# A change to a kernel

A Trainium2 kernel in raw Bass. Each change is traced through the code before it is run; then its result is given, and at the end why.

## The inputs

From the reference program:

~~~python
kernel_name = 'mk_xattn_ffn_d4_seqx_r8_1b00a1'
~~~

The reference program's inputs, by name, type and shape:

~~~text
x: float32 [32, 56, 128]
ctx_1024: float32 [32, 1500, 128]
mask_BxS2_ik0: int32 [32, 1500]
mask_BxS2_bk0: bool [32, 1500]
L0_xattn_Wq: float32 [128, 128]
L0_xattn_bq: float32 [128]
L0_xattn_Wk: float32 [128, 128]
L0_xattn_bk: float32 [128]
L0_ffn_gate_w: float32 [8, 128]
L0_ffn_gate_b: float32 [8]
L0_ffn_w1: float32 [8, 512, 128]
L0_ffn_b1: float32 [8, 512]
L0_ffn_w2: float32 [8, 128, 512]
L0_ffn_b2: float32 [8, 128]
L1_xattn_Wq: float32 [128, 128]
L1_xattn_bq: float32 [128]
L1_xattn_Wk: float32 [128, 128]
L1_xattn_bk: float32 [128]
L1_xattn_Wv: float32 [128, 128]
L1_xattn_bv: float32 [128]
L1_xattn_Wo: float32 [128, 128]
L1_xattn_bo: float32 [128]
L1_ffn_gate_w: float32 [128, 8]
L1_ffn_gate_b: float32 [8]
L1_ffn_w1: float32 [8, 128, 512]
L1_ffn_b1: float32 [8, 512]
L1_ffn_w2: float32 [8, 512, 128]
L1_ffn_b2: float32 [8, 128]
L2_xattn_w_q: float32 [128, 128]
L2_xattn_w_k: float32 [128, 128]
L2_xattn_w_v: float32 [128, 128]
L2_xattn_w_o: float32 [128, 128]
L2_ffn_w1: float32 [128, 512]
L2_ffn_b1: float32 [512]
L2_ffn_w2: float32 [512, 128]
L2_ffn_b2: float32 [128]
L3_xattn_ln_x_w: float32 [128]
L3_xattn_ln_x_b: float32 [128]
L3_xattn_ln_l_w: float32 [128]
L3_xattn_ln_l_b: float32 [128]
L3_xattn_Wq: float32 [128, 512]
L3_xattn_Wkv: float32 [128, 1024]
L3_xattn_q_scale: float32 [64]
L3_xattn_k_scale: float32 [64]
L3_xattn_Wo: float32 [512, 128]
L3_xattn_ln_o_w: float32 [128]
L3_xattn_ln_o_b: float32 [128]
L3_ffn_gate_w: float32 [2, 128]
L3_ffn_w1: float32 [2, 128, 512]
L3_ffn_b1: float32 [2, 512]
L3_ffn_w2: float32 [2, 512, 128]
L3_ffn_b2: float32 [2, 128]
L3_ffn_sw1: float32 [128, 512]
L3_ffn_sb1: float32 [512]
L3_ffn_sw2: float32 [512, 128]
L3_ffn_sb2: float32 [128]
~~~

## The kernel

This version passes the check below. Parts that the changes do not touch are left out, as marked.

~~~python
from contextlib import ExitStack
import concourse.bass as bass
from concourse import mybir
F32 = mybir.dt.float32
F32R = mybir.dt.float32r
I32 = mybir.dt.int32
ALU = mybir.AluOpType
ACT = mybir.ActivationFunctionType
AX = mybir.AxisListType
B, SQ, D = 32, 56, 128
SK = 1500
KT = 12
KP = SK // KT
TOK = B * SQ
NCH = 4
CH = TOK // NCH
NKC = 3
KC = SK // NKC
E, HID = 8, 512
HT = HID // D
TT = TOK // D
H16, DK = 16, 8
NG, HG = 2, 8
GF = HG * DK
GC = HG * SQ
HQ = H16 * SQ
RW = 2 * SQ
RT = HQ // RW
H8, DH = 8, 64
HQ3 = H8 * SQ
LN_EPS, L2_EPS = 1e-5, 1e-12
MAGIC = 12582912.0
MASKED = -1e9
# ... lines 34 to 40 stand in the diff
def one_ahead(eng, first, step, last):
    first(0, 0, 0)
    step(0, 0, 0)
    step(1, 1, 0)
    with eng.Fori(1, B // 2 - 1) as j:
        step(j * 2, 0, j)
        step(j * 2 + 1, 1, j)
    step(B - 2, 0, B // 2 - 1)
    last(B - 1, 1, B // 2 - 1)
# ... lines 50 to 53 left out
def wait(eng, sem, value):
    if not isinstance(value, int) or value > 0:
        eng.wait_ge(sem, value)
def plain(eng, s):
    eng.wait_ge(s.x_loaded, 16)
def start_at_one(nc, sems):
    with nc.Block() as block:
        @block.sync
        def _(sp):
            for sem in sems:
                sp.sem_inc(sem, 1)
def clear(nc, sems):
    with nc.Block() as block:
        @block.gpsimd
        def _(pool):
            for sem in sems:
                pool.sem_clear(sem)
def batch_of(b):
    return bass.ds(b * SQ, SQ)
def setup(nc, s, a):
    zeroed, consts_made = s.zeroed, s.consts_made
    with nc.Block() as block:
        @block.sync
        def _(sp):
            sp.dma_start(s.x_T[:, :], a["x_T"]).then_inc(s.x_loaded, 16)
            sp.wait_ge(s.x_loaded, 16)
        @block.gpsimd
        def _(pool):
            nc.gpsimd.memset(s.ident[:, :], 0.0).then_inc(zeroed, 1)
            pool.wait_ge(zeroed, 1)
            nc.gpsimd.affine_select(out=s.ident[:, :], in_=s.ident[:, :], compare_op=ALU.not_equal, fill=1.0,
                                    base=0, pattern=[[-1, D]], channel_multiplier=1).then_inc(consts_made, 1)
        @block.vector
        def _(dve):
            nc.vector.memset(s.ones[:, :], 1.0).then_inc(consts_made, 1)
            nc.vector.memset(s.average[:, :], 1.0 / D).then_inc(consts_made, 1)
            nc.vector.memset(s.eps[:, :], LN_EPS).then_inc(consts_made, 1)
            nc.vector.memset(s.eps_squared[:, :], LN_EPS * LN_EPS).then_inc(consts_made, 1)
def layer_norm(nc, s, name, src, dst, weight=None, bias=None, add_to=None, on_sync=None, on_pool=None,
# ... lines 93 to 97 left out
    tiles = [list(range(4 * c, min(4 * c + 4, TT))) for c in range(NCH)]
    def cols(t, c):
# ... lines 100 to 104 left out
        block = ctx.enter_context(nc.Block())
# ... lines 106 to 109 left out
            def _(sp):
                on_sync(sp)
        if on_pool is not None:
            @block.gpsimd
            def _(pool):
                on_pool(pool)
# ... lines 116 to 168 left out
        def _(pe):
            n = 0
            for i, (dst, w, src, bias, scale) in enumerate(pairs):
                if i:
                    pe.wait_ge(s.product_taken, n0 + n)
                for c in range(NCH):
                    nc.tensor.matmul(s.ps[0:w.shape[1], n % 8, 0:CH], w, src[:, c * CH:(c + 1) * CH],
                                     start=True, stop=True).then_inc(s.product_made, 1)
                    n += 1
# ... lines 178 to 187 left out
def load(nc, s, pairs):
    s.loads += len(pairs)
    with nc.Block() as block:
        @block.sync
        def _(sp):
            for dst, src in pairs:
                sp.dma_start(dst, src).then_inc(s.loaded, 16)
            sp.wait_ge(s.loaded, 16 * s.loads)
def attention_one_head(nc, s, a, norm):
# ... lines 197 to 199 left out
    with ExitStack() as ctx:
        def sb(name, shape, dt=F32):
            return ctx.enter_context(nc.sbuf_tensor(f"a0_{name}", shape, dt))
        sems = []
        def sem(name):
            sems.append(ctx.enter_context(nc.semaphore(f"a0_{name}")))
            return sems[-1]
# ... lines 207 to 211 left out
        chunk_max, row_max, shift = sb("chunk_max", [D, NKC]), sb("row_max", [D, 1]), sb("shift", [D, 1])
# ... lines 213 to 216 left out
        weights_loaded, padded, q_made, q_taken, qk_made, qk_taken, qbk_made, qbk_taken = (
            sem(n) for n in ("weights_loaded", "padded", "q_made", "q_taken", "qk_made", "qk_taken", "qbk_made",
                             "qbk_taken"))
# ... lines 220 to 223 left out
        probs_turned, turned_taken, mixed, scaled, out_turned, added, stats_made = (
# ... lines 225 to 234 left out
            def _(sp):
                for dst, src in ((wq[:, :], "L0_WqT"), (wk[:, :], "L0_Wk"), (bias[:, 0:1], "L0_bq"),
                                 (bias[:, 1:2], "L0_bk")):
                    sp.dma_start(dst, a[src]).then_inc(weights_loaded, 16)
                for b in range(2):
                    load_T(sp, b)
            @block.gpsimd
            def _(pool):
                nc.gpsimd.memset(q_pad[:, :, :], 0.0).then_inc(padded, 1)
        norm()
        batches = ExitStack()
        block = batches.enter_context(nc.Block())
# ... lines 247 to 261 left out
        def _(pe):
# ... lines 263 to 301 left out
            def mix(j):
# ... lines 303 to 307 left out
                for t in range(KT):
                    if t % TG == 0:
                        pe.wait_ge(turned_taken, j * NKC + t // TG + 1)
                    for u in range(2):
                        mm = nc.tensor.matmul(s.ps[QP * u:QP * u + QP, 6, 0:D], probs_T[:, t, QP * u:QP * u + QP],
                                              ctx_N[(2 * j + u) % NB][:, t, :], start=(t == 0), stop=(t == KT - 1),
                                              skip_group_check=True)
# ... lines 315 to 350 left out
        def _(dve):
            dve.wait_ge(weights_loaded, 64)
            dve.wait_ge(padded, 1)
            for c in range(NCH):
                dve.wait_ge(q_made, c + 1)
                nc.vector.tensor_scalar(q_pad[:, 8 * c:8 * c + 8, 0:SQ],
                                        s.ps[:, c, 0:CH].rearrange("d (b q) -> d b q", q=SQ), bias[:, 0:1], 1.0 / 32,
                                        ALU.add, ALU.mult).then_inc(q_taken, 1)
            dve.wait_ge(qbk_made, 1)
            nc.vector.tensor_copy(qbk[:, :], s.ps[:, 0, 0:PAIRS]).then_inc(qbk_taken, 1)
            def shifts(j):
# ... lines 362 to 366 left out
                nc.vector.tensor_reduce(row_max[:, :], chunk_max[:, :], AX.X, ALU.max, negate=True).then_inc(maxed, 1)
# ... lines 368 to 374 left out
            def scale(j):
# ... lines 376 to 379 left out
                nc.vector.tensor_scalar(out[:, :], s.ps[:, 6, 0:D], inv[:, 0:1], None, ALU.mult).then_inc(scaled, 1)
            def invert(j):
                dve.wait_ge(probs_made, j * NKC + NKC)
                nc.vector.tensor_reduce(row_sum[:, :], chunk_sum[:, :], AX.X, ALU.add).then_inc(summed, 1)
# ... lines 384 to 386 left out
                nc.vector.reciprocal(inv[:, :], row_sum[:, :]).then_inc(inverted, 1)
            def add(j):
                dve.wait_ge(out_turned, j + 1)
                cols = s.x_T[:, j * 2 * SQ:(j + 1) * 2 * SQ].rearrange("d (u q) -> d u q", u=2)
                nc.vector.tensor_tensor(cols, cols, s.ps[:, 7, 0:D].rearrange("d (u q) -> d u q", u=2)[:, :, 0:SQ],
                                        ALU.add).then_inc(added, 1)
# ... lines 393 to 400 left out
                    take_stats(2 * j - 1)
                    scale(j - 1)
                if j < PAIRS:
                    invert(j)
                if j:
                    add(j - 1)
                if j < PAIRS:
                    take_stats(2 * j)
# ... lines 409 to 414 stand in the diff
        sems = []
# ... lines 416 to 476 stand in the diff
                def chain(ins):
# ... lines 478 to 499 stand in the diff
                    chain(nc.vector.scalar_tensor_tensor(logits[:, :, :], won[:, :, :], -1e38, logits[:, :, :],
# ... lines 501 to 587 stand in the diff
    GR, GC4 = HPG * DK, HPG * SQ
    KQ = 3 * GR
    SHIFT = KQ + (2 if masked else 0)
    KS = SHIFT + 2
    NQ, NKB, NPR, GT = 3, 3, 6, 3
    PAIRS, SINGLES = RT, RT // 2
    ROWS = PAIRS + SINGLES
    PIECES = 12
    before_scores = [("rows", 1, 0), ("rows", 1, 1)]
    step_items = [[("rows", 1, n)] for n in range(2, ROWS)] + [[], []]
    step_items[1].append(("values", 1, 0))
    step_items[3].append(("values", 1, 1))
# ... lines 600 to 602 left out
    def of_batch(b, items):
        return [(kind, b + ahead, n) for kind, ahead, n in items if 0 <= b + ahead < B]
    prologue = [("keys", 0, n) for n in range(2)] + [("values", 0, n) for n in range(2)]
# ... lines 606 to 613 left out
    place = {item: k for k, item in enumerate(scratch)}
    made = {item: k + 1 for k, item in enumerate(scratch)}
# ... lines 616 to 635 left out
    with ExitStack() as ctx:
        def sb(name, shape, dt=F32, on=ctx):
            return on.enter_context(nc.sbuf_tensor(f"{layer}a_{name}", shape, dt))
        sems = []
        def sem(name):
            sems.append(ctx.enter_context(nc.semaphore(f"{layer}a_{name}")))
            return sems[-1]
# ... lines 643 to 648 left out
        q_dram = nc.dram_tensor(f"{layer}_q", [3, D, TOK], F32, kind="Internal").ap()
        valid = s.xn
        if masked:
            neg_dram = nc.dram_tensor(f"{layer}_neg", [B, 2, SK], F32, kind="Internal").ap()
            valid_dram = nc.dram_tensor(f"{layer}_valid", [B, SK], F32, kind="Internal").ap()
# ... lines 654 to 670 left out
        ones_set, products, scratch_dve, scratch_act = (
            sem(n) for n in ("ones_set", "products", "scratch_dve", "scratch_act"))
# ... lines 673 to 679 left out
        weights_loaded, mask_loaded, quads_loaded, zeroed, cut, prep, q_product, q_made, q_split = (
            sem(n) for n in ("weights_loaded", "mask_loaded", "quads_loaded", "zeroed", "cut", "prep", "q_product",
                             "q_made", "q_split"))
# ... lines 683 to 686 left out
        def load_first(sp):
# ... lines 688 to 703 left out
        def set_first(pool):
# ... lines 705 to 711 left out
            nc.gpsimd.affine_select(out=head_mask[:, :], in_=head_mask[:, :], compare_op=ALU.is_ge, fill=0.0,
                                    base=0, pattern=[[-DK, H16]], channel_multiplier=1).then_inc(cut, 1)
            pool.wait_ge(cut, 1)
            nc.gpsimd.affine_select(out=head_mask[:, :], in_=head_mask[:, :], compare_op=ALU.is_ge, fill=0.0,
                                    base=DK - 1, pattern=[[DK, H16]], channel_multiplier=-1).then_inc(cut, 1)
# ... lines 717 to 725 left out
        norm(on_sync=load_first, on_pool=set_first, squares=heads_out[:, 3, :])
        batches = ExitStack()
        block = batches.enter_context(nc.Block())
        @block.sync
        def _(sp):
# ... lines 731 to 770 left out
            def store_terms(first, chunks):
                sp.wait_ge(q_split, first + chunks)
                cols = slice(first * CH, (first + chunks) * CH)
# ... lines 774 to 1101 left out
def output_projection(nc, s, name, heads_out, wo_quad, bv_quad, bias):
    with ExitStack() as ctx:
        biased, product_made, added = (ctx.enter_context(nc.semaphore(f"{name}_{n}"))
                                       for n in ("biased", "product_made", "added"))
        blocks = ExitStack()
        block = blocks.enter_context(nc.Block())
        @block.tensor
        def _(pe):
            for c in range(NCH):
                pe.wait_ge(biased, c + 1)
                for g in range(4):
                    mm = nc.tensor.matmul(s.ps[:, c, 0:CH], wo_quad[:, g, :], heads_out[:, g, c * CH:(c + 1) * CH],
                                          start=(g == 0), stop=(g == 3))
                mm.then_inc(product_made, 1)
        @block.gpsimd
        def _(pool):
            for c in range(NCH):
                cols = heads_out[:, :, c * CH:(c + 1) * CH]
                nc.gpsimd.tensor_tensor(cols, cols, bcast(bv_quad[:, :], CH, 2), ALU.add).then_inc(biased, 1)
        @block.vector
        def _(dve):
            for c in range(NCH):
                dve.wait_ge(product_made, c + 1)
                nc.vector.scalar_tensor_tensor(s.x_T[:, c * CH:(c + 1) * CH], s.ps[:, c, 0:CH], bias,
                                               s.x_T[:, c * CH:(c + 1) * CH], ALU.add, ALU.add).then_inc(added, 1)
# ... lines 1127 to 1130 left out
        def sb(name, shape, dt=F32):
            return ctx.enter_context(nc.sbuf_tensor(f"q2_{name}", shape, dt))
        def sem(name):
            return ctx.enter_context(nc.semaphore(f"q2_{name}"))
        w1, w2, b1, b2 = sb("w1", [D, HID]), sb("w2", [D, HT, D]), sb("b1", [D, HT]), sb("b2", [D, 1])
# ... lines 1136 to 1139 left out
        weights, ready, hidden_made, scaled, cut, ends, sloped, joined, out_made = (
            sem(n) for n in ("weights", "ready", "hidden_made", "scaled", "cut", "ends", "sloped", "joined", "out_made"))
# ... lines 1142 to 1147 left out
        norm(on_sync=load_weights)
        block = ctx.enter_context(nc.Block())
# ... lines 1150 to 1190 left out
        def _(pool):
            for c in range(NCH):
                y0_c, y1_c, rest = y0[c % 2], y1[c % 2], clamped[c % 2]
                pool.wait_ge(ends, c * 2 + 2)
                nc.gpsimd.tensor_tensor(y1_c[:, :, :], y1_c[:, :, :], y0_c[:, :, :], ALU.subtract).then_inc(sloped, 1)
                pool.wait_ge(sloped, c * 2 + 1)
                pool.wait_ge(cut, c * CUTS + 5)
                nc.gpsimd.tensor_tensor(y1_c[:, :, :], y1_c[:, :, :], rest[:, :, :], ALU.mult).then_inc(sloped, 1)
# ... lines 1199 to 1253 left out
        def sb(name, shape, dt=F32):
            return ctx.enter_context(nc.sbuf_tensor(f"r3_{name}", shape, dt))
        def sem(name):
            return ctx.enter_context(nc.semaphore(f"r3_{name}"))
        w1, w2, b1, b2 = sb("w1", [D, NE, HID]), sb("w2", [D, NE * HT, D]), sb("b1", [D, NE * HT]), sb("b2", [D, NE])
        gate, gates = sb("gate", [D, 2]), sb("gates", [D, 2, D])
        bias = sb("bias", [D, 1])
        second = sb("second", [D, CH])
        routed_x = sb("routed_x", [D, 2, CH])
        hidden = sb("hidden", [D, 4, CH])
# ... lines 1264 to 1267 left out
        ready, gates_made, second_taken, route, hidden_made, hidden_taken, out_made, out_taken = (
            sem(n) for n in ("ready", "gates_made", "second_taken", "route", "hidden_made", "hidden_taken",
                             "out_made", "out_taken"))
        start_at_one(nc, [route, second_taken, out_taken, hidden_taken, out_made, hidden_made])
        NT = NE * HT
        block = ctx.enter_context(nc.Block())
# ... lines 1274 to 1334 left out
def attention_latents(nc, s, a):
    with ExitStack() as ctx:
        def sb(name, shape, dt=F32):
            return ctx.enter_context(nc.sbuf_tensor(f"l3_{name}", shape, dt))
        def sem(name):
            return ctx.enter_context(nc.semaphore(f"l3_{name}"))
# ... lines 1341 to 1354 left out
        loaded, columns_loaded, weights_loaded, others_loaded = (
            sem(n) for n in ("loaded", "columns_loaded", "weights_loaded", "others_loaded"))
        bias_made, bias_taken, rounded, rests = sem("bias_made"), sem("bias_taken"), sem("rounded"), sem("rests")
# ... lines 1358 to 1404 left out
                def _(pool):
                    for n, (whole, hi, lo) in enumerate(((wk, wk_hi, wk_lo), (latents, lat_hi, lat_lo))):
                        pool.wait_ge(rounded, n + 1)
                        nc.gpsimd.tensor_tensor(lo[:, :], whole[:, :], hi[:, :].bitcast(F32), ALU.subtract)\
                            .then_inc(rests, 1)
# ... lines 1410 to 1535 left out
        T = KT + 1
        NG = KT // 4
        LEAD = 4
        loop_space = ExitStack()
        def space(name, shape, dt=F32):
            return loop_space.enter_context(nc.sbuf_tensor(f"l3_{name}", shape, dt))
# ... lines 1542 to 1547 left out
        norms = space("norms", [KP, T, H8])
# ... lines 1549 to 1551 left out
        S = [space(f"S{u}", [KP, T, HQ3]) for u in range(2)]
# ... lines 1553 to 1578 left out
        block = batches.enter_context(nc.Block())
        @block.sync
        def _(sp):
            for b in range(1, B):
                sp.wait_ge(z_made, b)
                load_rows(sp, b)
# ... lines 1585 to 1848 left out
        def _(dve):
# ... lines 1850 to 1866 left out
            def scale_scores(b, i):
# ... lines 1868 to 1875 left out
                if t < KT:
                    ins = nc.vector.scalar_tensor_tensor(*heads_of, neg_cols[:, b, t:t + 1], factors, ALU.add, ALU.mult)
                else:
                    ins = nc.vector.tensor_tensor(*heads_of, factors, ALU.mult)
# ... lines 1880 to 1931 left out
            nc.vector.memset(norms[:, :, :], 1.0).then_inc(init, 1)
            dve.wait_ge(init, 1)
            center_latents(0)
            for b in range(-1, B):
# ... lines 1936 to 1962 left out
                elif b >= 1:
# ... lines 1964 to 1970 left out
        layer_norm(nc, s, "l3o", latents, s.xn, affine[:, 4:5], affine[:, 5:6], add_to=s.x_T)
def build(nc, a, out_T):
    with ExitStack() as ctx:
        def sb(name, shape, dt=F32):
            return ctx.enter_context(nc.sbuf_tensor(name, shape, dt))
        def sem(name):
            return ctx.enter_context(nc.semaphore(name))
        s = Shared()
        s.ps = ctx.enter_context(nc.psum_tensor("ps", [D, 8, 512], F32))
        s.x_T, s.xn, s.ident, s.ones = sb("x_T", [D, TOK]), sb("xn", [D, TOK]), sb("ident", [D, D]), sb("ones", [D, D])
        s.average, s.eps, s.eps_squared = sb("average", [D, D]), sb("eps", [D, 1]), sb("eps_squared", [D, 1])
        s.ctx_stats = sb("ctx_stats", [KP, B, KT, 6])
        s.means_made, s.centred, s.squared, s.vars_made, s.std_made, s.inverted, s.spread_made, s.scaled = (
            sem(n) for n in ("means_made", "centred", "squared", "vars_made", "std_made", "inverted", "spread_made",
                             "scaled"))
# ... lines 1986 to 1991 stand in the diff
            normalized(phase)
# ... lines 1993 to 2001 stand in the diff
        run(7, routed)
        with nc.Block() as block:
            @block.sync
            def _(sp):
                sp.dma_start(out_T, s.x_T[:, :]).then_inc(stored, 16)
                sp.wait_ge(stored, 16)
def _layouts(i, np):
    def by_tile(m):
        m = m.reshape((B, KP, KT) + m.shape[2:])
        return np.ascontiguousarray(np.moveaxis(m, (2, 1), (-2, -1))).reshape((B,) + m.shape[3:] + (SK,))
    a = {"x_T": i["x"].reshape(TOK, D).T, "ctx_N": i["ctx_1024"], "ctx_T": by_tile(i["ctx_1024"]),
# ... lines 2013 to 2025 left out
    a["L0_w1"] = i["L0_ffn_w1"].transpose(2, 0, 1).reshape(D, E * HID)
    a["L0_w2"] = i["L0_ffn_w2"].reshape(E, D, HT, D).transpose(3, 0, 2, 1).reshape(D, E * HT * D)
    a["L1_w1"] = i["L1_ffn_w1"].transpose(1, 0, 2).reshape(D, E * HID)
    a["L1_w2"] = i["L1_ffn_w2"].reshape(E, HT, D, D).transpose(2, 0, 1, 3).reshape(D, E * HT * D)
    for n in ("L0", "L1"):
        a[f"{n}_gate_b"] = i[f"{n}_ffn_gate_b"][None, :]
# ... lines 2032 to 2067 left out
~~~

## The check

Each version is built for the chip and then run in the instruction-level simulator with its race detector on. The run must end, and the outputs must be finite and agree with the reference within bounds. A version can fail by a data race, a semaphore race, a deadlock, NaN or inf, wrong values, a read of memory that it has not written, or a refusal by the build. The simulator fills memory that was never written with NaN and refuses most reads of bytes that still belong to an earlier tile.

## Change 1, to the kernel above

~~~diff
--- before.py
+++ after.py
@@ -34,7 +34,7 @@
 MASKED_PARTS = (-999817216.0, -182784.0)
 NEVER = -1e30
 class Shared:
-    norms = scaled_steps = products = loads = 0
+    norms = scaled_steps = products = loads = moves = 0
 def bcast(ap, n, at):
     shape = list(ap.shape)
     return ap.unsqueeze(at).broadcast_to(shape[:at] + [n] + shape[at:])
@@ -409,6 +409,12 @@
         batches.close()
         clear(nc, sems)
 def mixture(nc, s, a, layer, norm, top2):
+    WS = 2 * HID + HT
+    CHOICES = 2 if top2 else 1
+    NS = TT * CHOICES + E - 1
+    GROUP = 4
+    NG = (NS + GROUP - 1) // GROUP
+    LOADS = [range(n, min(n + 2 * GROUP, NS)) for n in range(0, NS, 2 * GROUP)]
     with ExitStack() as ctx:
         def sb(name, shape, dt=F32):
             return ctx.enter_context(nc.sbuf_tensor(f"{layer}f_{name}", shape, dt))
@@ -416,61 +422,203 @@
         def sem(name):
             sems.append(ctx.enter_context(nc.semaphore(f"{layer}f_{name}")))
             return sems[-1]
-        w1, w2 = sb("w1", [D, E * HID]), sb("w2", [D, E * HT * D])
-        moe_loaded = sem("moe_loaded")
+        w12 = sb("w12", [D, E * WS])
+        by_expert = w12[:, :].rearrange("p (e c) -> p e c", e=E)
+        gate_w, gate_b = sb("gate_w", [D, E]), sb("gate_b", [1, E])
+        b1, b2 = sb("b1", [D, E, HT]), sb("b2", [E, D])
+        b1_blocks = sb("b1_blocks", [D, E, HT, E])
+        expert_bias = sb("expert_bias", [E, D])
+        rank, earlier = sb("rank", [D, E]), sb("earlier", [D, D])
+        zero_row = sb("zero_row", [D, D])
+        logits, best, eq, won, second, sel, place = (sb(n, [D, TT, E]) for n in
+                                                     ("logits", "best", "eq", "won", "second", "sel", "place"))
+        row_max, row_rank = sb("row_max", [D, TT]), sb("row_rank", [D, TT])
+        sel_sum = sb("sel_sum", [D, E])
+        share, slot, row_of = (sb(n, [D, 2, TT], dt) for n, dt in (("share", F32), ("slot", F32), ("row_of", I32)))
+        tiles_of = sb("tiles_of", [E, D])
+        first, last, weights_at = (sb(n, [E, 1]) for n in ("first", "last", "weights_at"))
+        begun, owner = sb("begun", [E, NS]), sb("owner", [E, NS])
+        offset = sb("offset", [1, NS], I32)
+        x_rows = sb("x_rows", [D, TT, D])
+        slots, slots_T, y_rows = sb("slots", [D, NS, D]), sb("slots_T", [D, NS, D]), sb("y_rows", [D, NS, D])
+        weights = [sb(f"weights{n}", [D, WS]) for n in range(3)]
+        hidden = [sb(f"hidden{n}", [D, HT, D]) for n in range(2)]
+        back = [sb(f"back{c}", [D, TT, D]) for c in range(CHOICES)]
+        slots_dram = nc.dram_tensor(f"{layer}_slots", [NS * D, D], F32, kind="Internal").ap()
+        y_dram = nc.dram_tensor(f"{layer}_y", [NS * D, D], F32, kind="Internal").ap()
+        gate_loaded, weights_loaded, const_made, emptied = (
+            sem(n) for n in ("gate_loaded", "weights_loaded", "const_made", "emptied"))
+        def load_first(sp):
+            sp.dma_start(gate_w[:, :], a[f"{layer}_gate_w"]).then_inc(gate_loaded, 16)
+            sp.dma_start(gate_b[:, :], a[f"{layer}_gate_b"]).then_inc(gate_loaded, 16)
+            sp.wait_ge(const_made, 2)
+            sp.dma_start(slots_dram.rearrange("(k p) d -> p k d", p=D), bcast(zero_row[:, :], NS, 1)).then_inc(emptied, 16)
+            sp.dma_start(b1[:, :, :].rearrange("p e j -> p (e j)"), a[f"{layer}_b1"]).then_inc(gate_loaded, 16)
+            sp.dma_start(b2[:, :], a[f"{layer}_b2"]).then_inc(gate_loaded, 16)
+            sp.dma_start(by_expert[:, :, 0:HID], a[f"{layer}_w1"].rearrange("p (e c) -> p e c", e=E))\
+                .then_inc(weights_loaded, 16)
+            sp.dma_start(by_expert[:, :, HID:2 * HID], a[f"{layer}_w2"].rearrange("p (e c) -> p e c", e=E))\
+                .then_inc(weights_loaded, 16)
+        def set_first(pool):
+            nc.gpsimd.memset(zero_row[:, :], 0.0).then_inc(const_made, 1)
+            nc.gpsimd.memset(earlier[:, :], 1.0).then_inc(const_made, 1)
+            pool.wait_ge(const_made, 2)
+            nc.gpsimd.affine_select(out=earlier[:, :], in_=earlier[:, :], compare_op=ALU.is_ge, fill=0.0, base=-1,
+                                    pattern=[[1, D]], channel_multiplier=-1).then_inc(const_made, 1)
+            nc.gpsimd.memset(b1_blocks[:, :, :, :], 0.0).then_inc(const_made, 1)
+            for e in range(E):
+                nc.gpsimd.memset(rank[:, e:e + 1], float(E - e)).then_inc(const_made, 1)
+        norm(on_sync=load_first, on_pool=set_first)
+        (logits_made, rows_turned, x_rows_made, bias_blocks, bias_made, exps_made, step, chosen, ranked, counted, rounded,
+         based, owned, offsets_made, offset_ready, rows_ready, slots_loaded, slots_turned, slots_T_made,
+         weights_taken, hidden_made, hidden_taken, tile_done, y_taken, y_stored, weighed, back_turned, added) = (
+            sem(n) for n in (
+                "logits_made", "rows_turned", "x_rows_made", "bias_blocks", "bias_made", "exps_made", "step", "chosen",
+                "ranked", "counted", "rounded", "based", "owned", "offsets_made", "offset_ready", "rows_ready",
+                "slots_loaded", "slots_turned", "slots_T_made", "weights_taken", "hidden_made", "hidden_taken", "tile_done",
+                "y_taken", "y_stored", "weighed", "back_turned", "added"))
+        s.moves += TT * CHOICES
+        all_moved = 16 * s.moves
+        def in_group(g):
+            return min(GROUP, NS - g * GROUP)
+        def tokens(c):
+            return min(GROUP, TT - c * GROUP)
         with nc.Block() as block:
             @block.sync
             def _(sp):
-                sp.dma_start(w1[:, :], a[f"{layer}_w1"]).then_inc(moe_loaded, 16)
-                sp.dma_start(w2[:, :], a[f"{layer}_w2"]).then_inc(moe_loaded, 16)
-        norm()
-        gate_w, gate_b = sb("gate_w", [D, E]), sb("gate_b", [1, E])
-        b1, neg_b1, b2 = sb("b1", [D, E, HT]), sb("neg_b1", [D, E, HT]), sb("b2", [E, D])
-        b1_blocks = sb("b1_blocks", [D, E, HT, E])
-        rank = sb("rank", [D, E])
-        logits, best, eq, won, second, gates = (sb(n, [D, TT, E]) for n in
-                                                ("logits", "best", "eq", "won", "second", "gates"))
-        row_max, row_rank = sb("row_max", [D, TT]), sb("row_rank", [D, TT])
-        weight_hi, weight_lo = sb("weight_hi", [E, TOK], F32R), sb("weight_lo", [E, TOK], F32R)
-        weight_T = sb("weight_T", [E, TOK])
-        pick = sb("pick", [E, E, D], F32R)
-        expert_bias = sb("expert_bias", [E, D])
-        spread = sb("spread", [D, 2, CH])
-        hidden = sb("hidden", [D, 4, CH])
-        load(nc, s, [(gate_w[:, :], a[f"{layer}_gate_w"]), (gate_b[:, :], a[f"{layer}_gate_b"]),
-                                  (b1[:, :, :].rearrange("p e j -> p (e j)"), a[f"{layer}_b1"]),
-                                  (b2[:, :], a[f"{layer}_b2"])])
-        logits_made, gates_ready, step, exps_made, bias_made, rank_made = (
-            sem(n) for n in ("logits_made", "gates_ready", "step", "exps_made", "bias_made", "rank_made"))
-        with nc.Block() as block:
+                sp.wait_ge(s.scattered, all_moved)
+                for n, tiles in enumerate(LOADS):
+                    sp.dma_start(slots[:, tiles[0]:tiles[-1] + 1, :],
+                                 slots_dram[tiles[0] * D:(tiles[-1] + 1) * D].rearrange("(k p) d -> p k d", p=D))\
+                        .then_inc(slots_loaded, 16)
+                    sp.wait_ge(slots_loaded, 16 * n + 16)
+                for tiles in LOADS:
+                    sp.wait_ge(y_taken, (tiles[-1] + GROUP) // GROUP)
+                    sp.dma_start(y_dram[tiles[0] * D:(tiles[-1] + 1) * D].rearrange("(k p) d -> p k d", p=D),
+                                 y_rows[:, tiles[0]:tiles[-1] + 1, :]).then_inc(y_stored, 16)
+            @block.gpsimd
+            def _(pool):
+                pool.wait_ge(emptied, 16)
+                pool.wait_ge(x_rows_made, NCH)
+                pool.wait_ge(rows_ready, CHOICES)
+                for t in range(TT):
+                    for c in range(CHOICES):
+                        nc.gpsimd.indirect_dma_start(slots_dram, bass.IndirectOffsetOnAxis(row_of[:, c, t:t + 1], 0),
+                                                     x_rows[:, t, :], None).then_inc(s.scattered, 16)
+                pool.wait_ge(y_stored, 16 * len(LOADS))
+                for t in range(TT):
+                    for c in range(CHOICES):
+                        nc.gpsimd.indirect_dma_start(back[c][:, t, :], None, y_dram,
+                                                     bass.IndirectOffsetOnAxis(row_of[:, c, t:t + 1], 0))\
+                            .then_inc(s.gathered, 16)
             @block.tensor
             def _(pe):
+                def first_product(k):
+                    g = k // GROUP
+                    if k % GROUP == 0:
+                        pe.wait_ge(slots_T_made, g + 1)
+                    if k >= 3:
+                        pe.wait_ge(hidden_taken, k - 2)
+                    pe.wait_ge(weights_taken, k + 1)
+                    for j in range(HT):
+                        mm = nc.tensor.matmul(s.ps[:, 2 + k % 3, j * D:(j + 1) * D], weights[k % 3][:, j * D:(j + 1) * D],
+                                              slots_T[:, k, :], start=True, stop=True, skip_group_check=True)
+                    mm.then_inc(hidden_made, 1)
+                def second_product(k):
+                    g = k // GROUP
+                    if k % GROUP == 0 and g >= 2:
+                        pe.wait_ge(y_taken, g - 1)
+                    out = s.ps[:, 5 + g % 2, k % GROUP * D:(k % GROUP + 1) * D]
+                    nc.tensor.matmul(out, owner[:, k:k + 1].broadcast_to([E, D]), expert_bias[:, :], start=True, stop=False,
+                                     skip_group_check=True)
+                    pe.wait_ge(hidden_taken, k + 1)
+                    for j in range(HT):
+                        mm = nc.tensor.matmul(out, hidden[k % 2][:, j, :], weights[k % 3][:, HID + j * D:HID + (j + 1) * D],
+                                              start=False, stop=(j == HT - 1), skip_group_check=True)
+                    mm.then_inc(tile_done, 1)
+                def turn_slots(g):
+                    pe.wait_ge(slots_loaded, 16 * (g // 2) + 16)
+                    if g >= 2:
+                        pe.wait_ge(slots_T_made, g - 1)
+                    for i in range(in_group(g)):
+                        mm = nc.tensor.transpose(s.ps[:, g % 2, i * D:(i + 1) * D], slots[:, g * GROUP + i, :], s.ident[:, :])
+                    mm.then_inc(slots_turned, 1)
+                pe.wait_ge(gate_loaded, 64)
                 for t in range(TT):
                     nc.tensor.matmul(s.ps[:, 7, t * E:(t + 1) * E], s.xn[:, t * D:(t + 1) * D], gate_w[:, :],
-                                     start=(t == 0), stop=False, skip_group_check=True)
+                                     start=True, stop=False, skip_group_check=True)
                     mm = nc.tensor.matmul(s.ps[:, 7, t * E:(t + 1) * E], s.ones[0:1, :], gate_b[:, :],
                                           start=False, stop=True, skip_group_check=True)
                 mm.then_inc(logits_made, 1)
-                pe.wait_ge(moe_loaded, 32)
-                pe.wait_ge(bias_made, 2)
+                for c in range(NCH):
+                    for i in range(tokens(c)):
+                        t = c * GROUP + i
+                        mm = nc.tensor.transpose(s.ps[:, c, i * D:(i + 1) * D], s.xn[:, t * D:(t + 1) * D], s.ident[:, :])
+                    mm.then_inc(rows_turned, 1)
+                pe.wait_ge(chosen, 1)
+                nc.tensor.matmul(s.ps[:, 4, 0:TT * E], earlier[:, :], sel[:, :, :].rearrange("p t e -> p (t e)"), start=True,
+                                 stop=False, skip_group_check=True)
+                for n in range(1, TT):
+                    mm = nc.tensor.matmul(s.ps[:, 4, n * E:TT * E], s.ones[:, :],
+                                          sel[:, 0:TT - n, :].rearrange("p t e -> p (t e)"), start=False,
+                                          stop=(n == TT - 1), skip_group_check=True)
+                mm.then_inc(ranked, 1)
+                pe.wait_ge(chosen, 2)
+                nc.tensor.matmul(s.ps[0:E, 5, 0:D], sel_sum[:, :], s.ones[:, :], start=True, stop=True).then_inc(counted, 1)
+                nc.tensor.matmul(s.ps[0:E, 5, D:D + NS], s.ones[:, 0:E], earlier[:, 0:NS], start=True, stop=True,
+                                 skip_group_check=True).then_inc(counted, 1)
+                pe.wait_ge(rounded, 2)
+                nc.tensor.matmul(s.ps[:, 7, 256:256 + E], tiles_of[:, :], earlier[0:E, 0:E], start=True, stop=True,
+                                 skip_group_check=True).then_inc(based, 1)
+                nc.tensor.matmul(s.ps[0:E, 7, 384:385], earlier[0:E, 0:E], tiles_of[:, 0:1], start=True, stop=True,
+                                 skip_group_check=True).then_inc(based, 1)
+                pe.wait_ge(owned, 1)
+                nc.tensor.matmul(s.ps[0:1, 7, 448:448 + NS], weights_at[:, :], owner[:, :], start=True, stop=True,
+                                 skip_group_check=True).then_inc(offsets_made, 1)
+                pe.wait_ge(weights_loaded, 32)
+                pe.wait_ge(bias_blocks, 1)
                 for n in range(E * HT):
-                    mm = nc.tensor.matmul(s.ps[0:E, 6, 0:D], b1_blocks[:, n // HT, n % HT, :],
-                                          w2[:, n * D:(n + 1) * D], start=(n == 0), stop=(n == E * HT - 1))
-                mm.then_inc(logits_made, 1)
-                pe.wait_ge(gates_ready, 1)
-                for t in range(TT):
-                    mm = nc.tensor.transpose(s.ps[0:E, t // 4, (t % 4) * D:(t % 4 + 1) * D], gates[:, t, :], s.ident[:, :])
-                mm.then_inc(logits_made, 1)
+                    e, j = n // HT, n % HT
+                    mm = nc.tensor.matmul(s.ps[0:E, 6, 0:D], b1_blocks[:, e, j, :],
+                                          w12[:, e * WS + HID + j * D:e * WS + HID + (j + 1) * D], start=(n == 0),
+                                          stop=(n == E * HT - 1))
+                mm.then_inc(bias_made, 1)
+                for g in range(2):
+                    turn_slots(g)
+                pe.wait_ge(bias_blocks, 3)
+                for k in range(NS + 1):
+                    if k < NS:
+                        first_product(k)
+                    if k:
+                        second_product(k - 1)
+                    if k % GROUP == 0 and k // GROUP + 2 < NG:
+                        turn_slots(k // GROUP + 2)
+                for c in range(NCH):
+                    for i in range(tokens(c)):
+                        t = c * GROUP + i
+                        if top2:
+                            pe.wait_ge(weighed, 2 * t + 2)
+                        elif i == 0:
+                            pe.wait_ge(s.gathered, all_moved)
+                        mm = nc.tensor.transpose(s.ps[:, c, i * D:(i + 1) * D], back[0][:, t, :], s.ident[:, :])
+                    mm.then_inc(back_turned, 1)
             @block.scalar
             def _(act):
+                for c in range(NCH):
+                    act.wait_ge(rows_turned, c + 1)
+                    nc.scalar.activation(x_rows[:, c * GROUP:c * GROUP + tokens(c), :].rearrange("p t d -> p (t d)"),
+                                         s.ps[:, c, 0:tokens(c) * D], ACT.Copy).then_inc(x_rows_made, 1)
                 if top2:
                     act.wait_ge(exps_made, 1)
                     nc.scalar.activation(best[:, :, :], best[:, :, :], ACT.Exp).then_inc(exps_made, 1)
-            @block.gpsimd
-            def _(pool):
-                nc.gpsimd.memset(b1_blocks[:, :, :, :], 0.0).then_inc(bias_made, 1)
-                for e in range(E):
-                    nc.gpsimd.memset(rank[:, e:e + 1], float(E - e)).then_inc(rank_made, 1)
+                act.wait_ge(weights_loaded, 32)
+                act.wait_ge(bias_blocks, 2)
+                act.wait_ge(offset_ready, 1)
+                for k in range(NS):
+                    at = act.value_load(offset[0:1, k:k + 1], min_val=0, max_val=(E - 1) * WS)
+                    if k >= 3:
+                        act.wait_ge(tile_done, k - 2)
+                    nc.scalar.activation(weights[k % 3][:, :], w12[:, bass.ds(at, WS)], ACT.Copy).then_inc(weights_taken, 1)
             @block.vector
             def _(dve):
                 count = [0]
@@ -478,22 +626,20 @@
                     count[0] += 1
                     ins.then_inc(step, 1)
                     dve.wait_ge(step, count[0])
-                dve.wait_ge(bias_made, 1)
-                for e in range(E):
-                    ins = nc.vector.tensor_copy(b1_blocks[:, e, :, e], b1[:, e, :])
-                ins.then_inc(bias_made, 1)
-                chain(nc.vector.tensor_scalar(neg_b1[:, :, :], b1[:, :, :], -1.0, None, ALU.mult))
-                chain(nc.vector.tensor_copy(pick[:, :, :], bcast(s.ident[0:E, 0:E], D, 2)))
-                dve.wait_ge(rank_made, E)
-                dve.wait_ge(logits_made, 1)
-                chain(nc.vector.tensor_copy(logits[:, :, :].rearrange("p t e -> p (t e)"), s.ps[:, 7, 0:TT * E]))
-                def choose(values, chosen):
+                def choose(values, picked):
                     chain(nc.vector.tensor_reduce(row_max[:, :], values[:, :, :], AX.X, ALU.max))
                     chain(nc.vector.tensor_tensor(eq[:, :, :], values[:, :, :], bcast(row_max[:, :], E, 2), ALU.is_equal))
                     chain(nc.vector.tensor_tensor(eq[:, :, :], eq[:, :, :], bcast(rank[:, :], TT, 1), ALU.mult))
                     chain(nc.vector.tensor_reduce(row_rank[:, :], eq[:, :, :], AX.X, ALU.max))
-                    chain(nc.vector.tensor_tensor(chosen[:, :, :], eq[:, :, :], bcast(row_rank[:, :], E, 2), ALU.is_equal))
+                    chain(nc.vector.tensor_tensor(picked[:, :, :], eq[:, :, :], bcast(row_rank[:, :], E, 2), ALU.is_equal))
+                dve.wait_ge(const_made, 4 + E)
+                chain(nc.vector.tensor_reduce(weights_at[:, :], earlier[0:E, 0:E], AX.X, ALU.add))
+                chain(nc.vector.tensor_scalar(weights_at[:, :], weights_at[:, :], -float(WS), float((E - 1) * WS), ALU.mult,
+                                              ALU.add))
+                dve.wait_ge(logits_made, 1)
+                chain(nc.vector.tensor_copy(logits[:, :, :].rearrange("p t e -> p (t e)"), s.ps[:, 7, 0:TT * E]))
                 choose(logits, won)
+                picks = won
                 if top2:
                     nc.vector.tensor_tensor(best[:, :, :], logits[:, :, :], bcast(row_max[:, :], E, 2), ALU.subtract)\
                         .then_inc(exps_made, 1)
@@ -501,87 +647,86 @@
                                                          ALU.mult, ALU.add))
                     dve.wait_ge(exps_made, 2)
                     choose(logits, second)
-                    chain(nc.vector.tensor_tensor(won[:, :, :], won[:, :, :], second[:, :, :], ALU.add))
-                    chain(nc.vector.tensor_tensor(won[:, :, :], won[:, :, :], best[:, :, :], ALU.mult))
-                    chain(nc.vector.tensor_reduce(row_max[:, :], won[:, :, :], AX.X, ALU.add))
-                    chain(nc.vector.reciprocal(row_max[:, :], row_max[:, :]))
-                    chain(nc.vector.tensor_tensor(won[:, :, :], won[:, :, :], bcast(row_max[:, :], E, 2), ALU.mult))
-                nc.vector.tensor_copy(gates[:, :, :], won[:, :, :]).then_inc(gates_ready, 1)
-                dve.wait_ge(logits_made, 2)
-                chain(nc.vector.tensor_tensor(expert_bias[:, :], s.ps[0:E, 6, 0:D], b2[:, :], ALU.add))
-                dve.wait_ge(logits_made, 3)
-                for k in range(4):
-                    n = min(4, TT - 4 * k) * D
-                    chain(nc.vector.tensor_copy(weight_T[:, 4 * k * D:4 * k * D + n], s.ps[0:E, k, 0:n]))
-                chain(nc.vector.tensor_copy(weight_hi[:, :], weight_T[:, :]))
-                chain(nc.vector.tensor_tensor(weight_lo[:, :], weight_T[:, :], weight_hi[:, :].bitcast(F32), ALU.subtract))
-        hidden_made, hidden_taken, out_made, out_taken, spread_made, spread_taken = (
-            sem(n) for n in ("hidden_made", "hidden_taken", "out_made", "out_taken", "spread_made", "spread_taken"))
-        start_at_one(nc, [spread_taken, hidden_taken, out_taken, out_made])
-        NT = E * HT
-        with nc.Block() as block:
-            @block.tensor
-            def _(pe):
-                with pe.Fori(0, NCH) as c:
-                    def spread_weights(e):
-                        mm = nc.tensor.matmul(s.ps[:, 5 + e % 2, 0:CH], pick[:, e, :], weight_hi[:, bass.ds(c * CH, CH)],
-                                              start=True, stop=not top2)
-                        if top2:
-                            mm = nc.tensor.matmul(s.ps[:, 5 + e % 2, 0:CH], pick[:, e, :],
-                                                  weight_lo[:, bass.ds(c * CH, CH)], start=False, stop=True)
-                        mm.then_inc(spread_made, 1)
-                    def first_product(n):
-                        if n % HT == 0:
-                            pe.wait_ge(spread_taken, 1 + c * E + max(n // HT - 1, 0))
-                        if n >= 4:
-                            pe.wait_ge(hidden_taken, 1 + c * NT + n - 3)
-                        else:
-                            pe.wait_ge(hidden_taken, 1 + c * NT)
-                        nc.tensor.matmul(s.ps[:, n % 4, 0:CH], w1[:, n * D:(n + 1) * D],
-                                         s.xn[:, bass.ds(c * CH, CH)], start=True, stop=True).then_inc(hidden_made, 1)
-                    def second_product(n):
-                        pe.wait_ge(hidden_taken, 1 + c * NT + n + 1)
-                        mm = nc.tensor.matmul(s.ps[:, 4, 0:CH], w2[:, n * D:(n + 1) * D], hidden[:, n % 4, :],
-                                              start=False, stop=(n == NT - 1))
-                        mm.then_inc(out_made, 1)
-                    pe.wait_ge(out_taken, 1 + c)
-                    nc.tensor.matmul(s.ps[:, 4, 0:CH], expert_bias[:, :], weight_T[:, bass.ds(c * CH, CH)],
-                                     start=True, stop=False)
-                    for n in range(NT + 2):
-                        if n < NT:
-                            first_product(n)
-                            if n % HT == 0:
-                                spread_weights(n // HT)
-                        if n >= 2:
-                            second_product(n - 2)
-            @block.scalar
-            def _(act):
-                with act.Fori(0, NCH) as c:
-                    for e in range(E):
-                        act.wait_ge(spread_made, c * E + e + 1)
-                        if e >= 2:
-                            act.wait_ge(hidden_taken, 1 + c * NT + (e - 1) * HT)
-                        else:
-                            act.wait_ge(hidden_taken, 1 + c * NT)
-                        nc.scalar.activation(spread[:, e % 2, :], s.ps[:, 5 + e % 2, 0:CH], ACT.Copy)\
-                            .then_inc(spread_taken, 1)
-            @block.vector
-            def _(dve):
-                with dve.Fori(0, NCH) as c:
-                    for n in range(NT):
-                        e = n // HT
-                        dve.wait_ge(hidden_made, c * NT + n + 1)
-                        dve.wait_ge(spread_taken, 1 + c * E + e + 1)
-                        if n >= 4:
-                            dve.wait_ge(out_made, 1 + c * NT + n - 3)
-                        else:
-                            dve.wait_ge(out_made, 1 + c * NT)
-                        nc.vector.scalar_tensor_tensor(hidden[:, n % 4, :], s.ps[:, n % 4, 0:CH],
-                                                       neg_b1[:, e, n % HT:n % HT + 1], spread[:, e % 2, :],
-                                                       ALU.max, ALU.mult).then_inc(hidden_taken, 1)
-                    dve.wait_ge(out_made, 1 + c * NT + NT)
-                    nc.vector.tensor_tensor(s.x_T[:, bass.ds(c * CH, CH)], s.x_T[:, bass.ds(c * CH, CH)],
-                                            s.ps[:, 4, 0:CH], ALU.add).then_inc(out_taken, 1)
+                    nc.vector.tensor_tensor(sel[:, :, :], won[:, :, :], second[:, :, :], ALU.add).then_inc(chosen, 1)
+                else:
+                    nc.vector.tensor_copy(sel[:, :, :], won[:, :, :]).then_inc(chosen, 1)
+                dve.wait_ge(chosen, 1)
+                nc.vector.tensor_reduce(sel_sum[:, :], sel[:, :, :].rearrange("p t e -> p e t"), AX.X, ALU.add)\
+                    .then_inc(chosen, 1)
+                if top2:
+                    chain(nc.vector.tensor_tensor(eq[:, :, :], second[:, :, :], best[:, :, :], ALU.mult))
+                    chain(nc.vector.tensor_reduce(share[:, 1, :], eq[:, :, :], AX.X, ALU.add))
+                    chain(nc.vector.tensor_scalar(share[:, 0, :], share[:, 1, :], 1.0, None, ALU.add))
+                    chain(nc.vector.reciprocal(share[:, 0, :], share[:, 0, :]))
+                    chain(nc.vector.tensor_tensor(share[:, 1, :], share[:, 1, :], share[:, 0, :], ALU.mult))
+                dve.wait_ge(counted, 2)
+                nc.vector.tensor_scalar(tiles_of[:, :], s.ps[0:E, 5, 0:D], 1.0 / D, (D - 1.0) / (2 * D), ALU.mult, ALU.add)\
+                    .then_inc(rounded, 1)
+                dve.wait_ge(rounded, 1)
+                nc.vector.tensor_scalar(tiles_of[:, :], tiles_of[:, :], MAGIC, MAGIC, ALU.add, ALU.subtract)\
+                    .then_inc(rounded, 1)
+                dve.wait_ge(ranked, 1)
+                dve.wait_ge(based, 2)
+                chain(nc.vector.tensor_copy(place[:, :, :].rearrange("p t e -> p (t e)"), s.ps[:, 4, 0:TT * E]))
+                chain(nc.vector.scalar_tensor_tensor(place[:, :, :], bcast(s.ps[:, 7, 256:256 + E], TT, 1), float(D),
+                                                     place[:, :, :], ALU.mult, ALU.add))
+                for c, picks in enumerate((won, second)[:CHOICES]):
+                    chain(nc.vector.tensor_tensor(eq[:, :, :], picks[:, :, :], place[:, :, :], ALU.mult))
+                    chain(nc.vector.tensor_reduce(slot[:, c, :], eq[:, :, :], AX.X, ALU.add))
+                    nc.vector.tensor_copy(row_of[:, c, :], slot[:, c, :]).then_inc(rows_ready, 1)
+                chain(nc.vector.tensor_copy(first[:, :], s.ps[0:E, 7, 384:385]))
+                dve.wait_ge(rounded, 2)
+                chain(nc.vector.tensor_tensor(last[:, :], first[:, :], tiles_of[:, 0:1], ALU.add))
+                chain(nc.vector.tensor_scalar(begun[:, :], s.ps[0:E, 5, D:D + NS], first[:, 0:1], None, ALU.is_ge))
+                chain(nc.vector.tensor_scalar(owner[:, :], s.ps[0:E, 5, D:D + NS], last[:, 0:1], None, ALU.is_ge))
+                nc.vector.tensor_tensor(owner[:, :], begun[:, :], owner[:, :], ALU.subtract).then_inc(owned, 1)
+                dve.wait_ge(offsets_made, 1)
+                nc.vector.tensor_copy(offset[:, :], s.ps[0:1, 7, 448:448 + NS]).then_inc(offset_ready, 1)
+                for e in range(E):
+                    ins = nc.vector.tensor_copy(b1_blocks[:, e, :, e], b1[:, e, :])
+                ins.then_inc(bias_blocks, 1)
+                nc.vector.tensor_scalar(by_expert[:, :, 2 * HID:WS], b1[:, :, :], -1.0, None, ALU.mult).then_inc(bias_blocks, 1)
+                dve.wait_ge(bias_made, 1)
+                nc.vector.tensor_tensor(expert_bias[:, :], s.ps[0:E, 6, 0:D], b2[:, :], ALU.add).then_inc(bias_blocks, 1)
+                def take_slots(g):
+                    dve.wait_ge(slots_turned, g + 1)
+                    nc.vector.tensor_copy(slots_T[:, g * GROUP:g * GROUP + in_group(g), :].rearrange("p k d -> p (k d)"),
+                                          s.ps[:, g % 2, 0:in_group(g) * D]).then_inc(slots_T_made, 1)
+                def take_hidden(k):
+                    dve.wait_ge(hidden_made, k + 1)
+                    if k >= 2:
+                        dve.wait_ge(tile_done, k - 1)
+                    nc.vector.tensor_tensor(hidden[k % 2][:, :, :],
+                                            s.ps[:, 2 + k % 3, :].rearrange("p (j q) -> p j q", j=HT),
+                                            bcast(weights[k % 3][:, 2 * HID:WS], D, 2), ALU.max).then_inc(hidden_taken, 1)
+                def take_y(g):
+                    dve.wait_ge(tile_done, g * GROUP + in_group(g))
+                    nc.vector.tensor_copy(y_rows[:, g * GROUP:g * GROUP + in_group(g), :].rearrange("p k d -> p (k d)"),
+                                          s.ps[:, 5 + g % 2, 0:in_group(g) * D]).then_inc(y_taken, 1)
+                for g in range(2):
+                    take_slots(g)
+                for k in range(NS + 2):
+                    if k < NS:
+                        take_hidden(k)
+                    if k % GROUP == 2 and k // GROUP + 2 < NG:
+                        take_slots(k // GROUP + 2)
+                    if k >= GROUP + 1 and (k - GROUP - 1) % GROUP == 0:
+                        take_y((k - GROUP - 1) // GROUP)
+                done = (NS + 1 - GROUP - 1) // GROUP + 1
+                for g in range(done, NG):
+                    take_y(g)
+                for t in range(TT if top2 else 0):
+                    if t == 0:
+                        dve.wait_ge(s.gathered, all_moved)
+                    nc.vector.tensor_scalar(back[0][:, t, :], back[0][:, t, :], share[:, 0, t:t + 1], None, ALU.mult)\
+                        .then_inc(weighed, 1)
+                    dve.wait_ge(weighed, 2 * t + 1)
+                    nc.vector.scalar_tensor_tensor(back[0][:, t, :], back[1][:, t, :], share[:, 1, t:t + 1], back[0][:, t, :],
+                                                   ALU.mult, ALU.add).then_inc(weighed, 1)
+                for c in range(NCH):
+                    cols = s.x_T[:, c * GROUP * D:(c * GROUP + tokens(c)) * D]
+                    dve.wait_ge(back_turned, c + 1)
+                    nc.vector.tensor_tensor(cols, cols, s.ps[:, c, 0:tokens(c) * D], ALU.add).then_inc(added, 1)
         clear(nc, sems)
 def attention_16_heads(nc, s, a, layer, masked, biased, norm):
     G, HPG = 4, 4
@@ -1986,6 +2131,7 @@
         s.product_made, s.product_taken, s.loaded, s.x_loaded, s.zeroed, s.consts_made = (
             sem(n) for n in ("product_made", "product_taken", "loaded", "x_loaded", "zeroed", "consts_made"))
         stored = sem("stored")
+        s.scattered, s.gathered = sem("scattered"), sem("gathered")
         def normalized(phase, **beside):
             layer_norm(nc, s, f"norm{phase}", s.x_T, s.xn, **beside)
         def run(phase, stage, *args):
@@ -1993,9 +2139,9 @@
             stage(nc, s, a, *args)
         setup(nc, s, a)
         attention_one_head(nc, s, a, lambda: normalized(0))
-        mixture(nc, s, a, "L0", lambda: normalized(1), False)
+        mixture(nc, s, a, "L0", lambda **beside: normalized(1, **beside), False)
         attention_16_heads(nc, s, a, "L1", True, True, lambda **beside: normalized(2, **beside))
-        mixture(nc, s, a, "L1", lambda: normalized(3), True)
+        mixture(nc, s, a, "L1", lambda **beside: normalized(3, **beside), True)
         attention_16_heads(nc, s, a, "L2", False, False, lambda **beside: normalized(4, **beside))
         quantized(nc, s, a, lambda **beside: normalized(5, **beside))
         attention_latents(nc, s, a)
~~~

### Trace

1. Hunks in order.
- `Shared` gains `moves`.
- `mixture` gains `WS` = 1028, `NS` (14+7 = 21 for L0, 28+7 = 35 for L1), `NG` (6 and 9) and `LOADS` (3 and 5).
- New SBUF tiles, two DRAM scratch tensors, and `load_first` / `set_first`, which run beside the norm.
- Sync, pool, PE, ACT and DVE streams are rewritten as sort, scatter, per-tile FFN and gather. PSUM banks: 7 and 4-6 for routing, 0/1 slots, 2-4 hidden, 5/6 outputs.
- The dense per-expert loop and `start_at_one` go.
- `build` gains `scattered` and `gathered` and passes `**beside` to the norm.

2. Space for L1. `w12` is 32896 B. `slots`, `slots_T` and `y_rows` are 3 x 17920 = 53760. `weights` take 12336, `hidden` 4096, `back` 14336, `x_rows` 7168, and the small tiles about 7 KB. That is near 132 KB. The shared tiles add about 25 KB. The norm's temporaries are left out, but some 50 KB of the roughly 208 KB stays free for them.

3. Setup. `const_made` gets 2 from the memsets, 1 from `affine_select`, 1 from `b1_blocks` and 8 from `rank`, which is 12. DVE waits `4 + E` = 12. SP's wait for 2 covers `zero_row`. `gate_loaded` gets four DMAs and PE waits 64. `weights_loaded` gets two and is waited at 32. Both are full totals, so no partial DMA count can satisfy them. Does DVE read `b1` and `b2` unguarded? It first waits `logits_made`, which PE issues after `gate_loaded` 64.

4. Routing arithmetic. `earlier[p,i]` is 1 for i > p, so the bank 4 matmul counts earlier tokens of a tile. The terms n = 1..13 add earlier tiles through columns `n * E:TT * E`. `tiles_of` is round(count/128 + 127/256): 0 gives 0, 1 gives 1, 128 gives 1 and 129 gives 2, hence a ceiling. The tile sum is at most T+7 = NS. `weights_at` is (7-e)(-1028)+7196 = 1028e. Top offset plus WS is 8224, exactly the width of `w12`. An unused slot has a zero owner and offset 0, and its rows hold zeros.

5. Does `start=True` on every logits tile destroy earlier ones? Per the Trainium skill's PSUM page, the first flag clears written bits and not data. Each pair finishes before the next starts, and the bias matmul finds its own columns' bits set. The same holds for columns D.. of bank 5 and for the quarters of the output banks, each of which completes before the next begins.

6. Bank 7 is written again at 256, 384 and 448. The first two follow `rounded` 2, which DVE reaches after copying the logits. The third follows `owned`, after DVE's reads of 256 and 384. Bank 5's index columns are read before `owned`. Its next write is `second_product(0)`, after `bias_blocks` 3. Banks 4 and 6 are freed by the same wait.

7. Banks 0-3 first hold the turned rows, which ACT reads. `turn_slots(0)` waits `slots_loaded`, which follows `scattered`, which follows `x_rows_made` 4. Banks 2 and 3 are reached later through `slots_T_made`.

8. Scatter. Pool waits `emptied` 16, `x_rows_made` and `rows_ready`. Could two scatters hit one row? Slot = base x 128 + rank within the expert, unique for every (token, choice), and a token's two choices differ in expert because `won` is masked by -1e38. So the unordered scatters touch disjoint rows. `scattered` is waited at 224 for L0 and 672 for L1, the full running totals with (14+28) x 16 = 672, and it is never cleared between them.

9. Loads and stores. `turn_slots(g)` waits `16*(g//2)+16`; g = 5 needs 48 = 3 loads, and g = 8 needs 80 = 5 loads. SP waits after every load, so partial counts do not mix. Stores wait `(tiles[-1]+4)//4`: tile 7 gives 2, 20 gives 6 and 34 gives 9. Pool waits all of `y_stored` before it gathers.

10. Main loop, k = 0: PE needs `slots_T_made` 1 and `weights_taken` 1, then turns group 2 after `slots_T_made` 1. DVE takes group 2 at k = 2, before `first_product(8)` needs it. At k = 3 bank 2 is reused after `hidden_taken` 1, the reader of k = 0. ACT overwrites `weights[0]` after `tile_done` 1; the DVE read of its bias part came earlier, since `second_product(0)` waits `hidden_taken` 1. DVE overwrites `hidden[0]` at k = 2 after `tile_done` 1.

11. Middle. DVE at k = 5 takes y group 0 after `tile_done` 4. PE reaches that in its iteration 4, which needs `hidden_taken` no further than 4. `second_product(8)` waits `y_taken` 1, available from DVE k = 5. `turn_slots(4)` at PE k = 8 waits `slots_T_made` 3, given at DVE k = 2. No cycle appears.

12. Ends. For NS = 21 DVE takes y groups 0-4 in the loop, `done` = 17//4+1 = 5, then group 5 at `tile_done` 21. For NS = 35 groups 0-7 are in the loop, `done` = 31//4+1 = 8, then group 8 at 35. Slot groups end at 5 and 8 on both engines, since the conditions use the same `k // GROUP + 2 < NG`.

13. FFN algebra. `max(x, -b1) @ w2` plus `b1 @ w2 + b2` equals relu(x+b1) @ w2 + b2. `expert_bias` has that form, and the owner column broadcast as stationary operand selects it. -b1 is written to columns 1024..1027 before `bias_blocks` 2, which ACT awaits. Those columns are disjoint from the DMA ranges.

14. Weights of the choices. best = exp(l - max), so share1 = r and share0 = 1/(1+r), then share1 = r/(1+r). `exps_made` 2 precedes the read. Top-1 keeps weight 1, as before. The two steps on `back[0]` are separated by `weighed` 2t+1, and PE waits 2t+2.

15. Return. PE writes banks 0-3 after `gathered`, or `weighed` behind it. That follows the last `y_taken`, hence all DVE reads of slots and hidden. DVE adds bank c after `back_turned` c+1 while PE is in bank c+1. The 4, 4, 4, 2 tiles cover 14.

16. Operands. Each vector op has at most one PSUM input, pool touches no PSUM, and the indirect DMAs are on gpsimd with int32 offsets. `value_load` runs 21 and 35 times on ACT; how the builder allots its registers is not shown. The matmul for offsets gives integers up to 7196, which convert exactly.

17. Clearing. Every semaphore in `sems` with DMA increments is waited at its total inside the blocks: `gate_loaded`, `weights_loaded`, `emptied`, `slots_loaded`, `y_stored`. The clear comes in a later block.

18. Weighing: no failure was found. The riskiest new access is the unordered scatter into `slots_dram`, closed by unique `row_of` values and `sp.wait_ge(s.scattered, all_moved)`. Residual doubt lies in the repeated `value_load` and in how indirect DRAM writes are judged. The forecast is a pass.

Verdict before the run: it passes the check (chance of passing: 77 in 100).

### Result

The version passed the check.

## Why change 1 passed

A near version failed with a data race:

~~~text
PsumBankConflict: PSUM bank conflict (core 0): DVE READ(ps) and the earlier PE WRITE(ps) both use PSUM bank 5, partitions 0-31, and nothing orders them: the earlier instruction is PE instruction #834 and engine DVE is only synchronized with PE instructions through #833.
Prior Instruction I-2714 :  PE Matmult out=[dt.float32@ps_set+2688:[[4096, 8], [1, 21]]] in=[dt.float32@L0f_earlier_set:[[128, 128], [1, 21]], dt.float32@ones_set:[[128, 128], [1, 8]]] start_tensor_calc=True stop_tensor_calc=True tile_size=(128, 32) tile_position=(0, 0)  update:S[L0f_counted]++1
[cut]
~~~

From that version to this one (the hunks that bear on the fault; 10 others are left out):

~~~diff
--- before.py
+++ after.py
@@ -657,5 +660,5 @@
                     chain(nc.vector.reciprocal(share[:, 0, :], share[:, 0, :]))
                     chain(nc.vector.tensor_tensor(share[:, 1, :], share[:, 1, :], share[:, 0, :], ALU.mult))
-                dve.wait_ge(counted, 1)
+                dve.wait_ge(counted, 2)
                 nc.vector.tensor_scalar(tiles_of[:, :], s.ps[0:E, 5, 0:D], 1.0 / D, (D - 1.0) / (2 * D), ALU.mult, ALU.add)\
                     .then_inc(rounded, 1)
@@ -664,5 +667,5 @@
                     .then_inc(rounded, 1)
                 dve.wait_ge(ranked, 1)
-                dve.wait_ge(based, 1)
+                dve.wait_ge(based, 2)
                 chain(nc.vector.tensor_copy(place[:, :, :].rearrange("p t e -> p (t e)"), s.ps[:, 4, 0:TT * E]))
                 chain(nc.vector.scalar_tensor_tensor(place[:, :, :], bcast(s.ps[:, 7, 256:256 + E], TT, 1), float(D),
@@ -672,9 +675,7 @@
                     chain(nc.vector.tensor_reduce(slot[:, c, :], eq[:, :, :], AX.X, ALU.add))
                     nc.vector.tensor_copy(row_of[:, c, :], slot[:, c, :]).then_inc(rows_ready, 1)
-                dve.wait_ge(based, 2)
                 chain(nc.vector.tensor_copy(first[:, :], s.ps[0:E, 7, 384:385]))
                 dve.wait_ge(rounded, 2)
                 chain(nc.vector.tensor_tensor(last[:, :], first[:, :], tiles_of[:, 0:1], ALU.add))
-                dve.wait_ge(counted, 2)
                 chain(nc.vector.tensor_scalar(begun[:, :], s.ps[0:E, 5, D:D + NS], first[:, 0:1], None, ALU.is_ge))
                 chain(nc.vector.tensor_scalar(owner[:, :], s.ps[0:E, 5, D:D + NS], last[:, 0:1], None, ALU.is_ge))
~~~

The place most easily broken is DVE's first read of bank 5. PE writes two results there: the counts in `s.ps[0:E, 5, 0:D]` and the index row in `s.ps[0:E, 5, D:D + NS]`, each adding one to `counted`. DVE's first reader, the `tensor_scalar` into `tiles_of`, needs only the counts, but it now stands behind `dve.wait_ge(counted, 2)`, so PE has finished both.

The near version waited for 1. Its message names PE #834, whose output starts at element 2688 = 5 x 512 + 128, spans 8 partitions and 21 columns: the index-row matmul of L0. DVE was synchronized only through #833, the counts matmul. The DVE instruction is not named; it is likely that `tensor_scalar`.

The message and the PSUM page of the Trainium skill give the same rule: two engines must be ordered per bank and 32-partition quadrant, and disjoint columns do not help.

Bank 7 has the same shape: columns 256 and 384 are written back to back, and `dve.wait_ge(based, 2)` now precedes the first read of either. The near version read column 256 after `based` 1, so a second conflict was likely there (not run). After both waits, PE touches bank 7 again only behind `owned`, and bank 5 only behind `bias_blocks` 3.

On a chip. No chip run of this version is shown, and a pass in the simulator leaves that open.

The trace in hindsight. The forecast was right. The recounts hold: `const_made` 12, offsets to 7196, `scattered` 224 and 672, y groups 5 and 8 left for after the loop.

Step 6 decided the bank question, but only for later reuse: it has bank 5 "read before `owned`" and never tests DVE's first read against the second `counted` matmul, which is where the near version broke. Nor does it test bank 7's 256 against 384.

Step 2 leaves out the norm's temporaries, and step 16 rests on unseen register allotment for `value_load`. The build and run settle both, and step 18's doubt about indirect DRAM writes, for the checker only.

To carry over. When a rewrite packs several matmul results into one PSUM bank on the same quadrant, check that the other engine's first read waits for the last matmul that PE can issue there before PE itself must wait for that engine, not just for the one whose columns it reads.
